# Graph aggregation, linear attention and top-two expert feed-forward layer

A Trainium2 kernel in Tile, and a series of changes to it. Each change is traced through the code, then its result is given.

Edges are taken in tiles of 128: `make_U` gathers rows with one-hot matmuls, `make_V` sums edges that share a source, and `scatter` adds the rows by accumulating indirect DMA into four DRAM accumulators `acc_d`. Attention results wait in `mix_d`; `collect` sums `mix_d` and the accumulators into one of five `zrs` buffers, and `enter` normalises that tile of 512 tokens, computes router logits and scatters its rows by expert. `fetch`, `turn`, `layer1`, `turn2` and `layer2` then run the experts tile by tile. A `Plan` heap resumes Python generators in order of a made-up time, which fixes the order in which instructions are emitted. In the last phase `tc.manual_schedule(engines=ORDERED)` makes Pool, DVE, PE and Activation keep that order, while Tile adds the semaphores and the slot waits.

## The inputs

The reference program's inputs, by name, type and shape:

~~~text
x: float32 [12500, 256]
src: int32 [200000]
dst: int32 [200000]
edge_weight: float32 [200000]
L0_gnn_W: float32 [256, 256]
L0_gnn_b: float32 [256]
L0_mix_Wq: float32 [256, 256]
L0_mix_Wkv: float32 [512, 256]
L0_mix_Wproj: float32 [256, 256]
L0_mix_bproj: float32 [256]
L0_ffn_Wg: float32 [256, 8]
L0_ffn_bg: float32 [8]
L0_ffn_bias: float32 [8]
L0_ffn_W1: float32 [8, 256, 512]
L0_ffn_b1: float32 [8, 512]
L0_ffn_W2: float32 [8, 512, 256]
L0_ffn_b2: float32 [8, 256]
~~~

## The kernel

This version passes the check below. Parts that the changes do not touch are left out, as marked.

~~~python
import heapq
from contextlib import ExitStack
import concourse.bass as bass
import concourse.tile as tile
from concourse import mybir
from concourse.masks import make_identity
from concourse._compat import with_exitstack
F32 = mybir.dt.float32
F32R = mybir.dt.float32r
BF16 = mybir.dt.bfloat16
I32 = mybir.dt.int32
I16 = mybir.dt.int16
AF = mybir.ActivationFunctionType
ALU = mybir.AluOpType
AX = mybir.AxisListType
ET = mybir.EngineType
PSUM = bass.MemoryType.PSUM
DRAM = bass.MemoryType.DRAM
SYNC = mybir.DependencyInfo(mybir.DependencyClass.Sync, mybir.DependencyReason.DATA)
ORDERED = {ET.Pool, ET.DVE, ET.PE, ET.Activation}
P = 128
EPS = 1e-5
S = 4
TB = S * P
G = 8
NA = 4
RAMP = (0, 8, 24, 52)
EARLY = [-94, 10, 40, 75, 125]
FRONT, SCALE, MIX, WEIGHTS = 43.0, 1 / 40, 18.5, 10.0
XIN = 3
DEEP = 3
FIRST, LEAD, FAR = -40.0, 30.0, 13.0
ENTER, AHEAD, PART, SCHED, ZRS = 12.5, 6.0, 1.1, 0.12, 5
FULL = True
HOT, SPL, UB = 0, 1, 4
RB = 4
RSQRT = float(0x5F3759DF)
LOW = -1e30
class Plan:
    def __init__(self):
        self.heap, self.n, self.now = [], 0, 0.0
    def at(self, t, f):
        heapq.heappush(self.heap, (t, self.n, f))
        self.n += 1
    def follow(self, g, t0, scale=1.0, then=None):
        def step():
            try:
                t = next(g)
            except StopIteration:
                if then:
                    then()
                return
            self.at(t0 + scale * t, step)
        self.at(t0, step)
    def sequence(self, items):
        items = list(items)
        def go(i):
            if i < len(items):
                t, scale, g = items[i]
                self.follow(g, max(t, self.now), scale, lambda: go(i + 1))
        self.at(items[0][0], lambda: go(0))
    def run(self, until):
        while self.heap and self.heap[0][0] < until:
            self.now, _, f = heapq.heappop(self.heap)
            f()
class Turns:
    def __init__(self, n):
        self.n = n
    def take(self, t, k=1):
        while self.n < k:
            t += 0.5
            yield t
        self.n -= k
        return t
    def give(self, k=1):
        self.n += k
# ... lines 77 to 98 left out
):
    nc = tc.nc
    N, D = x.shape
    E = src.shape[0]
    NE, _, FF = W1.shape
    KC = D // P
    FC = FF // P
    H, HD = 8, D // 8
    NB = -(-N // TB)
    TE = E // P
    tail = E - TE * P
    NT = TE + (1 if tail else 0)
    NG = -(-NT // G)
    assert D == 2 * P and N % S == 0 and HD == 32
    def width(b):
        return min(TB, N - b * TB) // S
    def rows(t, b):
        w = width(b)
        return t[b * TB : b * TB + S * w, :].rearrange("(p s) d -> p s d", s=S)
    def row_bcast(v, n=None, off=0):
        n = n or v.shape[0]
        return bass.AP(tensor=v.tensor, offset=v.offset + off, ap=[[0, P], [1, n]])
    def f32(t):
        return t.bitcast(F32)
    def split(h, l, v):
        nc.scalar.copy(h, v)
        nc.vector.tensor_sub(l, v, f32(h))
    def products(ps, terms, first=True, last=True):
        for j, (a, b) in enumerate(terms):
            nc.tensor.matmul(
                ps, a, b, start=first and j == 0, stop=last and j == len(terms) - 1
            )
    dram = ctx.enter_context(tc.tile_pool(name="dram", bufs=1, space=DRAM))
    const = ctx.enter_context(tc.tile_pool(name="const", bufs=1))
    hw_d = dram.tile([N + P, D], F32, name="hw_d")
    acc_d = [dram.tile([N + P, D], F32, name=f"acc{a}_d") for a in range(NA)]
    mix_d = dram.tile([N, D], F32, name="mix_d")
    q_d = dram.tile([N, D], F32, name="q_d")
    ident = const.tile([P, P], F32, name="ident")
    make_identity(nc, ident)
    def rsqrt_steps(rs, ve, t, w):
        nc.vector.tensor_scalar(
            t[:w].bitcast(I32), ve[:w].bitcast(I32), 1, None, op0=ALU.arith_shift_right
        )
        yield
# ... lines 144 to 157 left out
    def layernorm_steps(pool, v, w):
        st = pool.tile([P, S, 6], F32, name="ln_st")
        mv = pool.tile([P, S, 2], F32, name="ln_mv")
        for s in range(S):
            nc.vector.bn_stats(st[:w, s], v[:w, s])
            if s:
                nc.vector.bn_aggr(mv[:w, s - 1], st[:w, s - 1])
            yield
        nc.vector.bn_aggr(mv[:w, S - 1], st[:w, S - 1])
        yield
        ve = pool.tile([P, S], F32, name="ln_ve")
        nc.vector.tensor_scalar(ve[:w], mv[:w, :, 1], EPS, None, op0=ALU.add)
        yield
        rs = pool.tile([P, S], F32, name="ln_rs")
        t = pool.tile([P, S], F32, name="ln_t")
        yield from rsqrt_steps(rs, ve, t, w)
        for s in range(S):
            if s % 2 == 0:
                yield
            nc.vector.tensor_scalar(
                v[:w, s], v[:w, s], mv[:w, s, 0:1], rs[:w, s : s + 1],
                op0=ALU.subtract, op1=ALU.mult,
            )
    edge = ExitStack()
    ed = edge.enter_context(tc.tile_pool(name="ed", bufs=2, side="right"))
    pse = edge.enter_context(tc.tile_pool(name="pse", bufs=2, space=PSUM))
    mixing = ExitStack()
    mx = mixing.enter_context(tc.tile_pool(name="mx", bufs=1, side="right"))
    front = ExitStack()
    wts = front.enter_context(tc.tile_pool(name="wts", bufs=1))
    fr = front.enter_context(tc.tile_pool(name="fr", bufs=1))
    src_f = ed.tile([P, NG * G], F32, name="src_f", bufs=1)
    w_t = ed.tile([P, NG * G], F32, name="w_t", bufs=1)
    astray = ed.tile([P, TE // P + 2], F32, name="astray", bufs=1)
    nc.gpsimd.memset(astray, 0.0)
    def need(g):
        return min(NB, (G * P * g * N // E + P + P // 2) // TB + 1)
    xin = {}
    def load_x(b):
        xin[b] = fr.tile([P, S, D], F32, name="xin", bufs=XIN)
        nc.sync.dma_start(xin[b][: width(b)], rows(x, b))
    load_x(0)
    wg_raw = fr.tile([P, KC, D], F32, name="wraw", bufs=5)
    nc.scalar.dma_start(wg_raw, gnn_W.rearrange("(kc p) o -> p kc o", p=P))
    first_i = ed.tile([1, NG], I32, name="first_i", bufs=1)
# ... lines 203 to 206 left out
    EP = max(p for p in range(1, P + 1) if E % p == 0)
    ends_d = [dram.tile([E], I16, name=f"{v}16_d") for v in ("src", "dst")]
    wide = []
    for v in (src, dst):
        wide.append(fr.tile([EP, E // EP], I32, name="wide", bufs=2))
# ... lines 212 to 214 left out
    def narrow():
        for v, to in zip(wide, ends_d):
            n = fr.tile([EP, E // EP], I16, name="narrow", bufs=2)
            nc.vector.tensor_copy(n, v)
            nc.scalar.dma_start(to.rearrange("(p e) -> p e", p=EP), n)
    pts, pms = Turns(1), Turns(2)
    CH = P
    def load_table(j):
        t0 = j * CH
        n = min(CH, TE - t0)
        raw = []
        for a, (v, dt) in enumerate(((src, I32), (dst, I32), (edge_weight, F32))):
            r = ed.tile([CH, P], dt, name=f"raw{a}", bufs=1)
            nc.sync.dma_start(
                r[:n], v[t0 * P : (t0 + n) * P].rearrange("(t e) -> t e", e=P)
            )
            raw.append(r)
        return raw, t0, n
    def find_astray(rel, total=None):
        under = ed.tile([P, CH], F32, name="under", bufs=1)
        n, m = rel.shape
        nc.vector.tensor_scalar(under[:n, :m], rel, 0.0, None, op0=ALU.is_lt)
        nc.vector.scalar_tensor_tensor(
            rel, rel, float(P) - 0.5, under[:n, :m], op0=ALU.is_gt, op1=ALU.add,
            **({} if total is None else dict(accum_out=total)),
        )
    def table(j, raw, t0, n):
        g0 = t0 // G
        t = 0.0
        for a, to in enumerate((src_f, None, w_t)):
            f = raw[a]
            if a < 2:
                f = ed.tile([CH, P], F32, name="rawf", bufs=1)
                nc.vector.tensor_copy(f[:n], raw[a][:n])
            t = yield from pts.take(t)
            pt = pse.tile([P, TB], F32, name="pt", bufs=1)
            nc.tensor.transpose(pt[:, :n], f[:n], ident[:n, :n])
            t += 1
            yield t
            if a == 1:
                rel = ed.tile([P, CH], F32, name="rel", bufs=1)
                whole = n // G * G
                nc.vector.tensor_sub(
                    rel[:, :whole].rearrange("p (g k) -> p g k", k=G),
                    pt[:, :whole].rearrange("p (g k) -> p g k", k=G),
                    first_bc[:, g0 : g0 + whole // G].unsqueeze(2).to_broadcast(
                        [P, whole // G, G]
                    ),
                )
                if whole < n:
                    g = g0 + whole // G
                    nc.vector.tensor_sub(
                        rel[:, whole:n],
                        pt[:, whole:n],
                        first_bc[:, g : g + 1].to_broadcast([P, n - whole]),
                    )
                find_astray(rel[:, :n], astray[:, j : j + 1])
            else:
                nc.vector.tensor_copy(to[:, t0 : t0 + n], pt[:, :n])
            pts.give()
            t += 1
            yield t
# ... lines 277 to 279 left out
    tail_i = ed.tile([P, 2], I32, name="tail_i", bufs=1)
    tail_f = ed.tile([P, 2], F32, name="tail_f", bufs=1)
# ... lines 282 to 291 left out
    whw = [wts.tile([P, KC, D], F32R, name=f"whw{i}") for i in range(2)]
    split(whw[0], whw[1], wg_raw)
    wk = [wts.tile([P, KC, D], F32R, name=f"wk{i}") for i in range(2)]
    wvT = wts.tile([P, KC, D], F32, name="wvT")
    wqT = [wts.tile([P, KC, D], F32R, name=f"wqT{i}") for i in range(2)]
    wpT = wts.tile([P, KC, D], F32, name="wpT")
    others = []
    for v, to in ((Wkv[:D], wk), (Wq, wqT), (Wkv[D:], wvT), (Wproj, wpT)):
        raw = fr.tile([P, KC, D], F32, name="wraw", bufs=5)
        nc.scalar.dma_start(raw, v.rearrange("(oc p) c -> p oc c", p=P))
        others.append((raw, to))
    def other_weights():
        t = 0.0
        for raw, to in others:
            for kc in range(KC):
                t = yield from pts.take(t)
                pt = pse.tile([P, TB], F32, name="pt", bufs=1)
# ... lines 309 to 319 left out
    NP = max(p for p in range(1, P + 1) if N % p == 0)
    PIECES = N // NP // 4
    assert N == NP * PIECES * 4
    zero = fr.tile([P, 4, D], F32, name="zero")
    nc.gpsimd.memset(zero, 0.0)
    bias = fr.tile([P, 4, D], F32, name="bias")
    b_in = fr.tile([P, 2, D], F32, name="b_in")
    nc.scalar.dma_start(b_in[:, 0], row_bcast(gnn_b))
    nc.scalar.dma_start(b_in[:, 1], row_bcast(bproj))
    inits = []
    def init_acc(a):
        nc.sync.dma_start(acc_d[a][N:, :], zero[:, 0])
        for i in range(PIECES):
            def piece(t):
                r = t[:N, :].rearrange("(p r) d -> p r d", p=NP)
                return r[:, 4 * i : 4 * i + 4]
            of = piece(x) if a == 0 else (bias if a == 1 else zero)[:NP]
            ins = nc.sync.dma_start(piece(acc_d[a]), of).ins
            inits.append(ins)
            if len(inits) > DEEP:
                tc.add_manual_dep(ins, inits[-1 - DEEP].name, SYNC, reason="pace")
            yield i
    nc.sync.dma_start(hw_d[N:, :], zero[:, 0])
    first_f = ed.tile([1, NG], F32, name="first_f", bufs=1)
    cap = ed.tile([1, NG], F32, name="cap", bufs=1)
    first_bc = ed.tile([P, NG], F32, name="first_bc", bufs=1)
    row_of = ed.tile([P, NG], F32, name="row_of", bufs=1)
    upto = ed.tile([P, P], F32, name="upto", bufs=1)
    spare = ed.tile([P, 1], F32, name="spare", bufs=1)
    lane = const.tile([P, 1], F32, name="lane")
    one_col = const.tile([P, 1], F32, name="one_col")
    nc.gpsimd.memset(one_col, 1.0)
    def tables():
        g = 0
        while g < NG:
            e = g
            while e < NG and need(e) == need(g):
                e += 1
            nc.gpsimd.memset(cap[:, g:e], float(N if need(g) == NB else need(g) * TB - P))
            g = e
        nc.vector.tensor_tensor(first_f, first_i, cap, op=ALU.min)
        nc.vector.tensor_copy(first_i, first_f)
        one_row = ed.tile([1, P], F32, name="one_row", bufs=1)
        nc.gpsimd.memset(one_row, 1.0)
        pt = pse.tile([P, TB], F32, name="pt", bufs=1)
        nc.tensor.matmul(pt[:, :NG], one_row, first_f, start=True, stop=True)
        nc.vector.tensor_copy(first_bc, pt[:, :NG])
        lane_i = ed.tile([P, 1], I32, name="lane_i", bufs=1)
        nc.gpsimd.iota(lane_i, pattern=[[0, 1]], base=0, channel_multiplier=1)
        nc.vector.tensor_copy(lane, lane_i)
        nc.vector.tensor_scalar(row_of, first_bc, lane, None, op0=ALU.add)
        nc.gpsimd.memset(upto, 1.0)
        nc.gpsimd.affine_select(
            out=upto, in_=upto, compare_op=ALU.is_ge, fill=0.0, base=0,
            pattern=[[-1, P]], channel_multiplier=1,
        )
        spare_i = ed.tile([P, 1], I32, name="spare_i", bufs=1)
        nc.gpsimd.iota(spare_i, pattern=[[0, 1]], base=N, channel_multiplier=1)
        nc.vector.tensor_copy(spare, spare_i)
        for _ in table(0, *raw0):
            pass
        if tail:
            nc.vector.tensor_copy(tail_f[:tail], tail_i[:tail])
            nc.vector.tensor_copy(src_f[:tail, TE : TE + 1], tail_f[:tail, 0:1])
            nc.vector.tensor_sub(
                tail_f[:tail, 1:2], tail_f[:tail, 1:2], first_bc[:tail, NG - 1 : NG]
            )
            j = astray.shape[1] - 1
            find_astray(tail_f[:tail, 1:2], astray[:tail, j : j + 1])
    ksum_p = wts.tile([P, 2, D], F32, name="ksum_p")
    nc.gpsimd.memset(ksum_p, 0.0)
    pctx = pse.tile([P, KC, D], F32, name="pctx", bufs=1)
    normed, done = set(), [0]
    def norm_steps(b):
        t = 0.0
        while b not in xin:
            t += 0.5
            yield t
        for _ in layernorm_steps(fr, xin[b], width(b)):
            t += 0.5
            yield t
        normed.add(b)
    def front_steps(b):
# ... lines 403 to 408 left out
        xh = fr.tile([P, KC, TB], F32R, name="xh")
        xl = fr.tile([P, KC, TB], F32R, name="xl")
        for kc in range(KC):
            t = yield from pts.take(t)
            pt = pse.tile([P, TB], F32, name="pt", bufs=1)
# ... lines 414 to 425 left out
        def product(s0, wt):
            ps = pse.tile([P, 2, D], F32, name="pm")
# ... lines 428 to 438 left out
        hwb = fr.tile([P, S, D], F32, name="hwb")
# ... lines 440 to 457 left out
        qb = fr.tile([P, S, D], F32, name="qb")
# ... lines 459 to 463 left out
        for i in range(len(queue) + 2):
# ... lines 465 to 467 left out
            if 0 <= i - 1 < len(queue):
                s0, wt = queue[i - 1]
                ps, ex = flow.pop(i - 1)
                if wt is wk:
                    to = fr.tile([P, 2, D], F32, name="kt")
# ... lines 473 to 479 left out
            if i < len(queue):
                ps = flow[i][0]
                ex = fr.tile([P, 2, D], F32, name="ex", bufs=2)
# ... lines 483 to 501 left out
    mixw = [mx.tile([P, KC, D], F32R, name=f"mixw{i}") for i in range(2)]
    ksum = mx.tile([P, D], F32, name="ksum")
    def contexts():
        t = 0.0
        t = yield from pms.take(t, 2)
        ones = fr.tile([P, P], F32, name="ones")
        nc.vector.memset(ones, 1.0)
        pk = pse.tile([P, D], F32, name="pm")
        for s in range(2):
            nc.tensor.matmul(pk, ones, ksum_p[:, s], start=s == 0, stop=s == 1)
        kx = fr.tile([P, KC, D], F32, name="kx")
# ... lines 513 to 516 left out
        pT = pse.tile([P, KC, KC, P], F32, name="pm")
# ... lines 518 to 522 left out
        kxT = fr.tile([P, KC, KC, P], F32, name="kxT")
# ... lines 524 to 526 left out
        pc = pse.tile([P, KC, P], F32, name="pm")
# ... lines 528 to 535 left out
        cs = fr.tile([P, KC, P], F32, name="cs")
# ... lines 537 to 542 left out
        pT = pse.tile([P, KC, P], F32, name="pm")
# ... lines 544 to 547 left out
        cT = fr.tile([P, KC, P], F32, name="cT")
# ... lines 549 to 551 left out
        pM = pse.tile([P, KC, D], F32, name="pm")
# ... lines 553 to 558 left out
    def mix_load(b):
        w = width(b)
        qb = mx.tile([P, S, D], F32, name="qin", bufs=2)
        nc.sync.dma_start(qb[:w], rows(q_d, b))
        return qb
    mixin = {}
    def mix_steps(b):
        w = width(b)
        qb = mixin.pop(b)
        xb = mx.tile([P, S, D], F32, name="mb", bufs=2)
        t = 0.0
        den = mx.tile([P, S, H], F32, name="den")
        for s0 in range(0, S, 2):
            s2 = slice(s0, s0 + 2)
            qk = mx.tile([P, 2, D], F32, name="eq")
# ... lines 574 to 597 left out
        qh = mx.tile([P, KC, TB], F32R, name="qh")
        ql = mx.tile([P, KC, TB], F32R, name="ql")
        for kc in range(KC):
            t = yield from pts.take(t)
            pt = pse.tile([P, TB], F32, name="pt", bufs=1)
# ... lines 603 to 614 left out
        for s0 in range(0, S, 2):
            t = yield from pms.take(t)
            po = pse.tile([P, 2, D], F32, name="pm")
# ... lines 618 to 633 left out
    def group_load(g):
# ... lines 635 to 643 left out
        raw = ed.tile([P, D], F32, name="win")
# ... lines 645 to 647 left out
        sb = ed.tile([P, G * P], I16, name="sbc", bufs=3)
        db = ed.tile([P, G * P], I16, name="dbc", bufs=3)
# ... lines 650 to 654 left out
    def group_split(g):
        h = ed.tile([P, D], F32R, name="winh")
        l = ed.tile([P, D], F32R, name="winl")
        split(h, l, wins[g])
        wins[g] = h, l
    def group_hot(g):
        hot = ed.tile([P, G * P], F32R, name="hot")
        nc.vector.tensor_scalar(
            hot, dbcs.pop(g), row_of[:, g : g + 1], None, op0=ALU.is_equal
        )
        hots[g] = hot
    def parts_of(t):
        return tail if t == TE else P
    equal, us, vs, idxs, cnts = {}, {}, {}, {}, {}
    def prepare(t):
        n = parts_of(t)
        eq = ed.tile([P, P], F32, name="eqm", bufs=10)
        k = t % G
        if t % 4 == 0:
            cnts[t // 4] = ed.tile([P, 4], F32, name="cnt", bufs=4)
            if t + 4 > TE:
                nc.vector.memset(cnts[t // 4], 0.0)
        nc.vector.scalar_tensor_tensor(
            eq[:n, :n], sbcs[t // G][:n, k * P : k * P + n], src_f[:n, t : t + 1],
            upto[:n, :n], op0=ALU.is_equal, op1=ALU.mult, accum_out=cnts[t // 4][:n, t % 4 : t % 4 + 1],
        )
        equal[t] = eq
    def index(q):
        t0, t1 = 4 * q, min(4 * q + 4, NT)
        m = t1 - t0
        to = ed.tile([P, 4], F32, name="to")
        idx = ed.tile([P, 4], I32, name="idx", bufs=4)
        nc.vector.tensor_scalar(
            to[:, :m], src_f[:, t0:t1], -1.0, spare, op0=ALU.mult, op1=ALU.add
        )
        nc.vector.scalar_tensor_tensor(
            to[:, :m], cnts.pop(q)[:, :m], 1.5, to[:, :m], op0=ALU.is_gt, op1=ALU.mult
        )
        nc.vector.tensor_add(idx[:, :m], to[:, :m], src_f[:, t0:t1])
        idxs[q] = idx
    def pair(t2):
        return [t for t in (2 * t2, 2 * t2 + 1) if t < NT]
    def make_U(t2):
        pu = pse.tile([P, 2, D], F32, name="pu")
        for t in pair(t2):
            g = t // G
            e = slice(t % G * P, t % G * P + P)
            products(pu[:, t % 2], [(hots[g][:, e], wins[g][i]) for i in range(2)])
        us[t2] = pu
    def weigh(t2):
        pu = us[t2]
        u = ed.tile([P, 2, D], F32, name="uw", bufs=3)
        for t in pair(t2):
            nc.scalar.activation(u[:, t % 2], pu[:, t % 2], AF.Copy, scale=w_t[:, t : t + 1])
        us[t2] = u
    def make_V(t2):
        pv = pse.tile([P, 2, D], F32, name="pv")
        u = us.pop(t2)
        for t in pair(t2):
            n = parts_of(t)
            nc.tensor.matmul(
                pv[:n, t % 2], equal.pop(t)[:n, :n], u[:n, t % 2], start=True, stop=True
            )
        vs[t2] = pv
    def scatter(t2):
        u = ed.tile([P, 2, D], F32, name="u", bufs=UB)
        pv = vs.pop(t2)
        ts = pair(t2)
        n = min(parts_of(t) for t in ts)
        if n == P:
            nc.scalar.copy(u[:, : len(ts)], pv[:, : len(ts)])
        else:
            for t in ts:
                nc.scalar.copy(u[: parts_of(t), t % 2], pv[: parts_of(t), t % 2])
        for t in ts:
            n = parts_of(t)
            nc.gpsimd.indirect_dma_start(
                out=acc_d[acc_of(t)],
                out_offset=bass.IndirectOffsetOnAxis(
                    ap=idxs[t // 4][:n, t % 4 : t % 4 + 1], axis=0
                ),
                in_=u[:n, t % 2],
                in_offset=None,
                compute_op=ALU.add,
            )
    def acc_of(t):
        return t % sum(t >= r for r in RAMP)
    plan = Plan()
    kv_ready = []
    def other():
        nc.vector.tensor_add(
            bias, *(b_in[:, i : i + 1].to_broadcast([P, 4, D]) for i in range(2))
        )
        yield from other_weights()
        kv_ready.append(1)
    NTAB = -(-TE // CH)
    CAP = N + P
    R = D + 1 + NE
    ZR = D + 16
    NO_TOKEN = 1 << 20
    NMAX = 64
    xs_d = dram.tile([NE * CAP + P, R], F32, name="xs_d")
    wgs = const.tile([P, KC, NE], F32, name="wgs")
    gb = const.tile([P, 2, NE], F32, name="gb")
    behind = const.tile([P, NE], F32, name="behind")
    below = const.tile([1, NE, NE], F32, name="below")
    ones = const.tile([P, P], BF16, name="ones")
    tri = const.tile([P, P], BF16, name="tri")
    tok0 = const.tile([P, S], I32, name="tok0")
    first = const.tile([P, NE], F32, name="first")
    base = const.tile([P, NE], F32, name="base")
    took = const.tile([1, NE], F32, name="took")
    slot = const.tile([1, NMAX], F32, name="slot")
    padrow = const.tile([P, R], F32, name="padrow")
    dot = const.tile([1, 1], F32, name="dot")
    def ffn_constants():
# ... lines 771 to 774 left out
        def ramp(to, pattern, base):
            i = const.tile(list(to.shape), I32, name="ramp_" + to.name)
            nc.gpsimd.iota(i, pattern=pattern, base=base, channel_multiplier=0)
            nc.vector.tensor_copy(to, i)
# ... lines 779 to 798 left out
    def early_weights():
        front.close()
        fw = ctx.enter_context(tc.tile_pool(name="fw", bufs=1))
        for n in ("w1h", "w1l"):
            weights[n] = fw.tile([P, NE, KC, FF], F32R, name=n)
        weights["w2h"] = fw.tile([P, NE, FC, D], F32R, name="w2h")
        t = 0.0
        for e in range(NE):
            for W, n in ((W1, "w1"), (W2, "w2")):
                v = mx.tile([P, 2, KC * FF // 2], F32, name="stage", bufs=2)
# ... lines 809 to 818 left out
                for i in range(2):
                    t += 1
                    yield t + 2
                    if l is False:
                        nc.scalar.copy(h[:, i], v[:, i])
                    else:
                        split(h[:, i], l[:, i], v[:, i])
        weights["early"] = True
    after_mix = ExitStack()
    zrs = []
    def more_weights():
        t = 0.0
        while "early" not in weights:
            t += 1
            yield t
        mixing.close()
        early = ctx.enter_context(tc.tile_pool(name="early", bufs=1))
        stage = after_mix.enter_context(tc.tile_pool(name="stage", bufs=1, side="right"))
        w2l = weights["w2l"] = early.tile([P, NE, FC, D], F32R, name="w2l")
        for b in range(2):
            zrs.append(early.tile([P, S, ZR], F32, name=f"zr{b}"))
            nc.sync.dma_start(zrs[b][: width(b), :, :D], rows(mix_d, b))
        for e in range(NE):
            for k in range(0, FC, 2):
                v = stage.tile([P, 2, D], F32, name="stage")
                nc.sync.dma_start(
                    v, W2[e, k * P : (k + 2) * P].rearrange("(fc p) d -> p fc d", p=P)
                )
                t += 1.5
                yield t + 2
                nc.vector.tensor_sub(
                    w2l[:, e, k : k + 2], v, f32(weights["w2h"][:, e, k : k + 2])
                )
    plan.follow(init_acc(0), -91.0, 50.0 / PIECES)
    for a in range(1, NA):
        t0 = RAMP[a - 1] - 4
        plan.follow(init_acc(a), t0, (RAMP[a] - 4 - t0) / PIECES)
    plan.follow(other(), -84.0, 0.5)
    def start(b):
        if b < len(EARLY):
            return EARLY[b]
        return EARLY[-1] + FRONT * (b + 1 - len(EARLY))
    def scale(b):
        return SCALE * (start(b + 1) - start(b)) if b else 1.0
# ... lines 863 to 867 left out
    for j in range(1, NTAB):
        t0 = CH * j - 60.0
        def go(j=j, t0=t0):
            g = table(j, *load_table(j))
            plan.follow(g, t0 + 4.0, 2.0)
        plan.at(t0, go)
    MIXS = start(NB - 1) + FRONT + 8
    plan.follow(contexts(), MIXS, 1.0, lambda: plan.follow(early_weights(), plan.now, WEIGHTS))
    for b in range(NB):
        def pre(b=b):
            mixin[b] = mix_load(b)
# ... lines 879 to 884 left out
    total_i = const.tile([1, 1], I32, name="total_i")
    def count_astray():
        some = ed.tile([P, 1], F32, name="some", bufs=1)
        nc.vector.tensor_reduce(some, astray, axis=AX.X, op=ALU.add)
        pt = pse.tile([P, TB], F32, name="pt", bufs=1)
        nc.tensor.matmul(pt[:1, :1], some, one_col, start=True, stop=True)
        nc.vector.tensor_copy(total_i, pt[:1, :1])
    plan.at(NT - 20.0, count_astray)
    NPAIR = -(-NT // 2)
# ... lines 894 to 899 left out
            def run(f):
                if p >= 0:
                    plan.run(now + f)
# ... lines 903 to 926 left out
    def astray_tile(off, g, n):
        sc = ed.tile([P, 3], I32, name="ends")
# ... lines 929 to 932 left out
        wc = ed.tile([P, 1], F32, name="weight")
        nc.sync.dma_start(wc[:n], edge_weight[bass.ds(off, n)].rearrange("(p o) -> p o", o=1))
        ef = ed.tile([P, 3], F32, name="ends_f")
# ... lines 936 to 939 left out
        rows_of = ed.tile([P, 2, D], F32, name="uw", bufs=3)
# ... lines 941 to 947 left out
        pt = pse.tile([P, TB], F32, name="pt", bufs=1)
        nc.tensor.transpose(pt[:, :n], ef[:n, 0:1].to_broadcast([n, P]), ident[:n, :n])
        eq = ed.tile([P, P], F32, name="eqm", bufs=10)
        cn = ed.tile([P, 4], F32, name="cnt", bufs=4)
        nc.vector.scalar_tensor_tensor(
            eq[:n, :n], pt[:n, :n], ef[:n, 0:1], upto[:n, :n],
            op0=ALU.is_equal, op1=ALU.mult, accum_out=cn[:n, 0:1],
        )
        to = ed.tile([P, 4], F32, name="to")
        nc.vector.tensor_scalar(
            to[:n, :1], ef[:n, 0:1], -1.0, spare[:n], op0=ALU.mult, op1=ALU.add
        )
        nc.vector.scalar_tensor_tensor(
            to[:n, :1], cn[:n, :1], 1.5, to[:n, :1], op0=ALU.is_gt, op1=ALU.mult
        )
        nc.vector.tensor_add(sc[:n, 2:], to[:n, :1], ef[:n, 0:1])
        pv = pse.tile([P, 2, D], F32, name="pv")
        nc.tensor.matmul(pv[:n, 0], eq[:n, :n], rows_of[:n, 1], start=True, stop=True)
        u = ed.tile([P, 2, D], F32, name="u", bufs=UB)
        nc.scalar.copy(u[:n, 0], pv[:n, 0])
        nc.gpsimd.indirect_dma_start(
            out=acc_d[0],
            out_offset=bass.IndirectOffsetOnAxis(ap=sc[:n, 2:], axis=0),
# ... lines 971 to 978 left out
    with tc.If(many > 0):
# ... lines 980 to 982 left out
        for t in range((NG - 1) * G, NT):
            astray_tile(t * P, NG - 1, parts_of(t))
    after_mix.close()
    edge.close()
    fl = ctx.enter_context(tc.tile_pool(name="fl", bufs=1))
    b1s = fl.tile([P, NE, FF], F32, name="b1s")
    b2s = fl.tile([P, NE, D], F32, name="b2s")
    fe = ctx.enter_context(tc.tile_pool(name="fe", bufs=2))
    ft = ctx.enter_context(tc.tile_pool(name="ft", bufs=2))
    psp = ctx.enter_context(tc.tile_pool(name="psp", bufs=2, space=PSUM))
    w1h, w1l, w2h, w2l = (weights[n] for n in ("w1h", "w1l", "w2h", "w2l"))
    zrs += [fe.tile([P, S, ZR], F32, name=f"zr{b}", bufs=1) for b in range(2, ZRS)]
    def biases():
        t = 0.0
        for v, to, name in ((b1, b1s, "h"), (b2, b2s, "y")):
            b_in = ft.tile([P, to.shape[2]], F32, name=name, **({"bufs": 1} if name == "y" else {}))
            nc.scalar.dma_start(b_in[:NE], v)
            for e in range(NE):
                t += 1
                yield t
                pb = psp.tile([P, FF], F32, name="ph")
                pb = pb[:, : to.shape[2]]
                nc.tensor.matmul(
                    pb, ident[:NE, e : e + 1].to_broadcast([NE, P]), b_in[:NE],
                    start=True, stop=True,
                )
                nc.scalar.copy(to[:, e], pb)
    plan = Plan()
    groups = {}
    def members(*k):
        return groups.setdefault(k, [])
    loaded, counts, pls = {}, {}, {}
    def add_part(zr, a, b):
        spacer()
        nc.gpsimd.dma_start(
            zr[: width(b), :, :D], rows(acc_d[a], b), accum_op=ALU.add
        )
    def collect(b):
        w = width(b)
        n = b if b < 2 else b + 2
        zr = loaded[b] = zrs[n % ZRS]
        if b >= 2:
            nc.sync.dma_start(zr[:w, :, :D], rows(mix_d, b))
            for a in range(NA):
                yield (a + 1) * PART
                add_part(zr, a, b)
            return
        other = zrs[n + 2]
        half = NA // 2
        nc.sync.dma_start(other[:w, :, :D], rows(acc_d[half], b))
        for a in range(half):
            yield 0.2 * a
            add_part(zr, a, b)
            if half + 1 + a < NA:
                yield 0.2 * a + 0.1
                add_part(other, half + 1 + a, b)
        for s in range(0, S, 2):
            yield 0.5
            s2 = slice(s, s + 2)
            nc.vector.tensor_add(zr[:w, s2, :D], zr[:w, s2, :D], other[:w, s2, :D])
    def spacer():
        nc.gpsimd.memset(dot, 0.0)
    def scatter_rows(c, rows_of, idx):
        spacer()
        ins = nc.gpsimd.indirect_dma_start(
            out=xs_d,
            out_offset=bass.IndirectOffsetOnAxis(ap=idx, axis=0),
            in_=rows_of,
            in_offset=None,
        ).ins
        for g in ("rows", "tiles"):
            tc.declare_no_dep(ins, group=g, reason="rows of their own")
        tc.add_to_no_dep_group("rows", ins)
        members("rows", c).append(ins)
    def enter(b, c):
# ... lines 1058 to 1060 left out
        t = 0.0
        ins = nc.sync.dma_start(rows(out, b), xb[:w]).ins
        tc.declare_no_dep(ins, group="add", reason="rows of tokens that no earlier tile has")
        members("init", c).append(ins)
        nc.vector.tensor_scalar(
            zr[:w].bitcast(I32)[:, :, D], tok0[:w], b * TB, None, op0=ALU.add
        )
        for _ in layernorm_steps(fe, xb, w):
            t += 0.25
            yield t
        if b == 0 or b >= 2:
            pls[0] = psp.tile([P, 2, S * NE], F32, name="pl", bufs=1)
        pl = pls[0][:, b % 2]
        zTs = {}
        def logits(s0):
            for s in range(2):
                for kc in range(KC):
                    nc.tensor.matmul(
                        pl[:w, (s0 + s) * NE : (s0 + s + 1) * NE],
                        zTs[s0][:, kc, s * w : (s + 1) * w],
                        wgs[:, kc],
                        start=kc == 0,
                        stop=kc == KC - 1,
                    )
        for s0 in range(0, S, 2):
            t += 0.75
            yield t
            if s0:
                logits(s0 - 2)
            zTs[s0] = fe.tile([P, KC, 2 * P], F32, name="zT", bufs=1)
            pt = psp.tile([P, KC, 2 * P], F32, name="pt")
            for kc in range(KC):
                for s in range(2):
                    nc.tensor.transpose(
                        pt[:, kc, s * w : (s + 1) * w],
                        zr[:w, s0 + s, kc * P : (kc + 1) * P],
                        ident[:w, :w],
                    )
            nc.scalar.copy(zTs[s0][:, :, : 2 * w], pt[:, :, : 2 * w])
        t += 0.75
        yield t
# ... lines 1102 to 1104 left out
        lg = fe.tile([P, S, NE], F32, name="lg")
# ... lines 1106 to 1110 left out
        def spread(v):
            return v[:w].unsqueeze(2).to_broadcast([w, S, NE])
        rev = behind[:w].unsqueeze(1).to_broadcast([w, S, NE])
        v = fe.tile([P, 2, S], F32, name="v")
        oh = fe.tile([P, 2, S, NE], F32, name="oh")
        am = fe.tile([P, S], F32, name="am")
        cur = lg
        for k in range(2):
# ... lines 1119 to 1134 left out
            if k == 0:
                t += 0.25
                yield t
                cur = fe.tile([P, S, NE], F32, name="lg2")
# ... lines 1139 to 1143 left out
        M = fe.tile([P, S, NE], BF16, name="M")
        nc.vector.tensor_add(M[:w], oh[:w, 0], oh[:w, 1])
        dv = fe.tile([P, S], F32, name="dv")
# ... lines 1147 to 1150 left out
        pp = psp.tile([P, TB], F32, name="pt")
# ... lines 1152 to 1164 left out
        wt = fe.tile([P, 2, S], F32, name="wt")
# ... lines 1166 to 1168 left out
        dest = fe.tile([P, S, NE], F32, name="dest")
# ... lines 1170 to 1176 left out
        if b + 1 == ends[c]:
            counts[c] = fe.tile([1, NE], F32, name="count", bufs=4)
            nc.vector.tensor_sub(counts[c], base[0:1], first[0:1])
            begin_schedule(c)
        sel = fe.tile([P, 2, S, NE], F32, name="sel")
# ... lines 1182 to 1187 left out
        to = fe.tile([P, 2, S], F32, name="to")
# ... lines 1189 to 1194 left out
        idx = fe.tile([P, 2, S], I32, name="idx", bufs=3)
# ... lines 1196 to 1206 left out
    def schedule(c, n, last):
        def new(name, shape=(1, NE), dt=F32):
            return fe.tile(list(shape), dt, name="sch_" + name, bufs=1)
        def bc(v, shape, axis):
            return v.unsqueeze(axis).to_broadcast(shape)
        cnt = counts.pop(c)
# ... lines 1213 to 1250 left out
        tab = fe.tile([1, 2, n], I32, name="tab", bufs=6)
# ... lines 1252 to 1278 left out
    def fetch(q):
# ... lines 1280 to 1288 left out
        z = ft.tile([P, R], F32, name="z", bufs=3)
# ... lines 1290 to 1292 left out
        for x in members("rows", c):
            tc.add_manual_dep(ins, x.name, SYNC, reason="its rows")
        tc.add_to_no_dep_group("tiles", ins)
        live[q] = dict(z=z)
    def turn(q):
        d = live[q]
        z = d.pop("z")
        pt = psp.tile([P, TB], F32, name="pt")
# ... lines 1301 to 1304 left out
        d["zh"] = ft.tile([P, KC * P], F32R, name="zh")
        d["zl"] = ft.tile([P, KC * P], F32R, name="zl")
        split(d["zh"], d["zl"], pt[:, : KC * P])
        d["meta"] = ft.tile([P, 1 + NE], F32, name="meta", bufs=8)
        nc.vector.tensor_copy(d["meta"], z[:, D:R])
    def of(v, e):
        return v[:, bass.ds(e, 1)].rearrange("p a f -> p (a f)")
    def layer(ps, h, l, wh, wl, e, n):
        products(
            ps,
            [
                (a[:, k * P : (k + 1) * P], of(v[:, :, k], e))
                for k in range(n)
                for a, v in ((h, wh), (h, wl), (l, wh))
            ],
        )
    def layer1(q):
# ... lines 1322 to 1331 left out
        ph = psp.tile([P, FF], F32, name="ph")
        layer(ph, d["zh"], d["zl"], w1h, w1l, e, KC)
        d["h"] = ft.tile([P, FF], F32, name="h")
        nc.vector.tensor_add(d["h"], ph, of(b1s, e))
    def turn2(q):
        d = live[q]
        pT = psp.tile([P, FF], F32, name="pT")
# ... lines 1339 to 1342 left out
        d["hh"] = ft.tile([P, FF], F32R, name="hh")
        d["hl"] = ft.tile([P, FF], F32R, name="hl")
# ... lines 1345 to 1349 left out
    def layer2(q):
# ... lines 1351 to 1353 left out
        py = psp.tile([P, D], F32, name="py", bufs=1)
        layer(py, d["hh"], d["hl"], w2h, w2l, e, FC)
        y = ft.tile([P, D], F32, name="y", bufs=1)
        nc.vector.tensor_add(y, py, of(b2s, e))
        y2 = ft.tile([P, D], F32, name="y2", bufs=3)
# ... lines 1359 to 1373 left out
        for x in members("init", c):
            tc.add_manual_dep(ins, x.name, SYNC, reason="its rows start as x")
        for x in adds[-2:]:
            tc.add_manual_dep(ins, x.name, SYNC, reason="adds to the same rows")
# ... lines 1378 to 1380 left out
    NC = len(ends)
# ... lines 1382 to 1393 left out
    def finished(b):
        c = chunk_of[b]
        unfinished[c] -= 1
        if unfinished[c]:
            return
        if c == NC - 1:
            pi = fl.tile([P, NE], I32, name="pad_i")
            nc.vector.tensor_scalar(pi, base, lane, None, op0=ALU.add)
            for e in range(NE):
                scatter_rows(c, padrow, pi[:, e : e + 1])
        entered.add(c)
    def begin_schedule(c):
        n = upto_tile[c] - (upto_tile[c - 1] if c else 0)
        if n:
            g = schedule(c, n, c == NC - 1)
            plan.follow(((SCHED if c else 0.01) * i for i, _ in enumerate(g, 1)), plan.now)
    def begin(b):
        t0, sc, ss = (FIRST + 0.01 * b, 1.0, 0.5) if b < 2 else (2 * S * b - LEAD, 1.0, 1.0)
        def when(t):
            return t0 + sc * min(t, ENTER) + ss * max(t - ENTER, 0.0)
        plan.follow(collect(b), t0 - (1.0 if b < 2 else FAR if b == 2 else AHEAD))
        def go():
            plan.follow(
                (when(t) - t0 for t in enter(b, chunk_of[b])), t0, 1.0, lambda: finished(b)
            )
        plan.at(t0, go)
    for b in range(NB):
        begin(b)
    plan.follow(biases(), FIRST + 1.0, 0.7)
    NTILE = upto_tile[-1]
    with tc.manual_schedule(engines=ORDERED):
        while not (slots and 0 in entered):
            plan.run(plan.heap[0][0] + 0.001)
        for q in range(NTILE + 5):
            if q < NTILE:
                fetch(q)
            if 0 <= q - 3 < NTILE:
                layer1(q - 3)
            plan.run(q + 0.25)
            if 0 <= q - 2 < NTILE:
                turn(q - 2)
# ... lines 1435 to 1441 left out
_INS = [
# ... lines 1443 to 1446 left out
_OUTS = [((12500, 256), "float32")]
def kernel(**inputs):
# ... lines 1449 to 1455 left out
    for name in _INS:
        a = _np.ascontiguousarray(inputs[name])
        arrays[f"in_{name}_dram"] = a
        args.append(
            nc.dram_tensor(
# ... lines 1461 to 1463 left out
    for i, (shape, dtype) in enumerate(_OUTS):
        dt = _mybir.dt.from_np(_np.dtype(dtype))
        args.append(nc.dram_tensor(f"out_{i}_dram", shape, dt, kind="ExternalOutput").ap())
# ... lines 1467 to 1472 left out
~~~

## The check

Each version is built for the chip and then run in the instruction-level simulator with its race detector on. The run must end, and the outputs must be finite and agree with the reference within bounds. A version can fail by a data race (a PSUM bank conflict among them), a semaphore race, a deadlock, NaN or inf, wrong values, a read of memory that it has not written, or a refusal by the build. The simulator fills memory that was never written with NaN and refuses most reads of bytes that still belong to an earlier tile. Tile gives a tile its slot at its first write; tiles of one tag take their slots in the order in which the code first writes them, while other ready work may be reordered; a deadlock over slots is found when the kernel is built.

## Change 1, to the kernel above

~~~diff
--- before.py
+++ after.py
@@ -26,10 +26,12 @@
 NA = 4
 RAMP = (0, 8, 24, 52)
 EARLY = [-94, 10, 40, 75, 125]
-FRONT, SCALE, MIX, WEIGHTS = 43.0, 1 / 40, 18.5, 10.0
+FRONT, SCALE, MIX, WEIGHTS = 43.0, 1 / 40, 17.5, 10.0
 XIN = 3
 DEEP = 3
-FIRST, LEAD, FAR = -40.0, 30.0, 13.0
+ENTERS = ((-19.5, 1.0, 0.5), (-17.5, 1.0, 0.5), (-5.5, 0.5, 0.5), (2.0, 0.7, 0.6), (6.5, 0.8, 0.8))
+COLLECTS = ((-21.0, 1.0), (-20.999, 1.0), (-20.8, 0.2), (-13.0, 1.8), (0.5, 1.0))
+LEAD, B1S, B2S, W2S, SCH0 = 30.0, -20.0, -3.0, 1.5, 0.1
 ENTER, AHEAD, PART, SCHED, ZRS = 12.5, 6.0, 1.1, 0.12, 5
 FULL = True
 HOT, SPL, UB = 0, 1, 4
@@ -827,27 +829,32 @@
     after_mix = ExitStack()
     zrs = []
     def more_weights():
-        t = 0.0
+        t, turn = 0.0, []
         while "early" not in weights:
             t += 1
             yield t
         mixing.close()
         early = ctx.enter_context(tc.tile_pool(name="early", bufs=1))
-        stage = after_mix.enter_context(tc.tile_pool(name="stage", bufs=1, side="right"))
+        stage = after_mix.enter_context(tc.tile_pool(name="stage", bufs=2, side="right"))
         w2l = weights["w2l"] = early.tile([P, NE, FC, D], F32R, name="w2l")
         for b in range(2):
             zrs.append(early.tile([P, S, ZR], F32, name=f"zr{b}"))
             nc.sync.dma_start(zrs[b][: width(b), :, :D], rows(mix_d, b))
         for e in range(NE):
-            for k in range(0, FC, 2):
-                v = stage.tile([P, 2, D], F32, name="stage")
-                nc.sync.dma_start(
-                    v, W2[e, k * P : (k + 2) * P].rearrange("(fc p) d -> p fc d", p=P)
-                )
-                t += 1.5
-                yield t + 2
+            for k in range(FC):
+                turn.append((e, k))
+        vs = {}
+        for i in range(len(turn) + 1):
+            if i < len(turn):
+                e, k = turn[i]
+                v = vs[i] = stage.tile([P, D], F32, name="stage")
+                nc.sync.dma_start(v, W2[e, k * P : (k + 1) * P])
+            t += W2S
+            yield t
+            if i >= 1:
+                e, k = turn[i - 1]
                 nc.vector.tensor_sub(
-                    w2l[:, e, k : k + 2], v, f32(weights["w2h"][:, e, k : k + 2])
+                    w2l[:, e, k], vs.pop(i - 1), f32(weights["w2h"][:, e, k])
                 )
     plan.follow(init_acc(0), -91.0, 50.0 / PIECES)
     for a in range(1, NA):
@@ -992,21 +999,18 @@
     psp = ctx.enter_context(tc.tile_pool(name="psp", bufs=2, space=PSUM))
     w1h, w1l, w2h, w2l = (weights[n] for n in ("w1h", "w1l", "w2h", "w2l"))
     zrs += [fe.tile([P, S, ZR], F32, name=f"zr{b}", bufs=1) for b in range(2, ZRS)]
-    def biases():
-        t = 0.0
-        for v, to, name in ((b1, b1s, "h"), (b2, b2s, "y")):
-            b_in = ft.tile([P, to.shape[2]], F32, name=name, **({"bufs": 1} if name == "y" else {}))
-            nc.scalar.dma_start(b_in[:NE], v)
-            for e in range(NE):
-                t += 1
-                yield t
-                pb = psp.tile([P, FF], F32, name="ph")
-                pb = pb[:, : to.shape[2]]
-                nc.tensor.matmul(
-                    pb, ident[:NE, e : e + 1].to_broadcast([NE, P]), b_in[:NE],
-                    start=True, stop=True,
-                )
-                nc.scalar.copy(to[:, e], pb)
+    def bias(v, to, pool, name):
+        b_in = pool.tile([P, to.shape[2]], F32, name=name, bufs=1)
+        nc.scalar.dma_start(b_in[:NE], v)
+        for e in range(NE):
+            yield e
+            pb = psp.tile([P, FF], F32, name="ph")
+            pb = pb[:, : to.shape[2]]
+            nc.tensor.matmul(
+                pb, ident[:NE, e : e + 1].to_broadcast([NE, P]), b_in[:NE],
+                start=True, stop=True,
+            )
+            nc.scalar.copy(to[:, e], pb)
     plan = Plan()
     groups = {}
     def members(*k):
@@ -1019,15 +1023,15 @@
         )
     def collect(b):
         w = width(b)
-        n = b if b < 2 else b + 2
-        zr = loaded[b] = zrs[n % ZRS]
+        ring = (0, 1, 4, 2, 3)
+        zr = loaded[b] = zrs[ring[b % ZRS]]
         if b >= 2:
             nc.sync.dma_start(zr[:w, :, :D], rows(mix_d, b))
             for a in range(NA):
                 yield (a + 1) * PART
                 add_part(zr, a, b)
             return
-        other = zrs[n + 2]
+        other = zrs[b + 2]
         half = NA // 2
         nc.sync.dma_start(other[:w, :, :D], rows(acc_d[half], b))
         for a in range(half):
@@ -1087,7 +1091,10 @@
             yield t
             if s0:
                 logits(s0 - 2)
-            zTs[s0] = fe.tile([P, KC, 2 * P], F32, name="zT", bufs=1)
+            if b < 2:
+                zTs[s0] = ft.tile([P, FF], F32, name="h").rearrange("p (k t) -> p k t", k=KC)
+            else:
+                zTs[s0] = fe.tile([P, KC, 2 * P], F32, name="zT", bufs=1)
             pt = psp.tile([P, KC, 2 * P], F32, name="pt")
             for kc in range(KC):
                 for s in range(2):
@@ -1402,16 +1409,31 @@
             for e in range(NE):
                 scatter_rows(c, padrow, pi[:, e : e + 1])
         entered.add(c)
+    waiting = []
     def begin_schedule(c):
+        waiting.append(c)
+        if len(waiting) == 1:
+            next_schedule()
+    def next_schedule():
+        c = waiting[0]
         n = upto_tile[c] - (upto_tile[c - 1] if c else 0)
+        def done():
+            waiting.pop(0)
+            if waiting:
+                next_schedule()
         if n:
             g = schedule(c, n, c == NC - 1)
-            plan.follow(((SCHED if c else 0.01) * i for i, _ in enumerate(g, 1)), plan.now)
+            plan.follow(((SCHED if c else SCH0) * i for i, _ in enumerate(g, 1)), plan.now, 1.0, done)
+        else:
+            done()
     def begin(b):
-        t0, sc, ss = (FIRST + 0.01 * b, 1.0, 0.5) if b < 2 else (2 * S * b - LEAD, 1.0, 1.0)
+        t0, sc, ss = ENTERS[b] if b < len(ENTERS) else (2 * S * b - LEAD, 1.0, 1.0)
         def when(t):
             return t0 + sc * min(t, ENTER) + ss * max(t - ENTER, 0.0)
-        plan.follow(collect(b), t0 - (1.0 if b < 2 else FAR if b == 2 else AHEAD))
+        if b < len(COLLECTS):
+            plan.follow(collect(b), *COLLECTS[b])
+        else:
+            plan.follow(collect(b), t0 - AHEAD)
         def go():
             plan.follow(
                 (when(t) - t0 for t in enter(b, chunk_of[b])), t0, 1.0, lambda: finished(b)
@@ -1419,7 +1441,8 @@
         plan.at(t0, go)
     for b in range(NB):
         begin(b)
-    plan.follow(biases(), FIRST + 1.0, 0.7)
+    plan.follow(bias(b1, b1s, fe, "zT"), B1S, 0.01)
+    plan.follow(bias(b2, b2s, ft, "y"), B2S, 0.1)
     NTILE = upto_tile[-1]
     with tc.manual_schedule(engines=ORDERED):
         while not (slots and 0 in entered):
~~~

This change retimes the phases, splits `biases` into two `bias` generators, queues the `schedule` generators, reorders the `zrs` ring, halves the `stage` loads, and lets early `zT` tiles use tag `h`. Two things are to be checked: whether each `zrs` buffer is reloaded only after its previous contents are read, and whether tiles tagged `h` and `zT` are released without waiting on later instructions of an ordered engine.

`other = zrs[b + 2]` lends `zrs[2]` and `zrs[3]` to `collect(0)` and `collect(1)`, whose closing `tensor_add` comes at -20.5 and -20.499. The ring `(0, 1, 4, 2, 3)` gives these buffers to tiles 3 and 4, loaded at -13.0 and 0.5. From tile 5 on, `collect(b)` starts at 8b - 36. The kernel's steady state reloads a buffer 34 units after its `enter` starts. For tiles 0 to 4, 34 units end at 3.75, 5.75, 11.5, 23.65 and 33.7; the reloads come at 4, 12, 20, 28 and 36. Every reload is emitted after the reads.

`bias(b1, b1s, fe, "zT")` emits its matmuls from -20.0, 0.01 apart; the next `zT` belongs to `enter(2)`, after -5.5. From there starts lie 7.5, 4.5, 3.5 and then 8 apart, on clocks never faster, while one `enter` spans 1.5 units of its clock from first `zT` to the `yield` after its loop.

Tag `h` has two slots. `enter(1)` follows `enter(0)` by 2.0, so the matmuls freeing each slot are emitted earlier. `layer1` first runs at `q` = 3.

Verdict: it passes the check.

Result: the version passed the check.

## Change 2, on top of change 1

~~~diff
--- before.py
+++ after.py
@@ -1091,10 +1091,7 @@
             yield t
             if s0:
                 logits(s0 - 2)
-            if b < 2:
-                zTs[s0] = ft.tile([P, FF], F32, name="h").rearrange("p (k t) -> p k t", k=KC)
-            else:
-                zTs[s0] = fe.tile([P, KC, 2 * P], F32, name="zT", bufs=1)
+            zTs[s0] = fe.tile([P, KC, 2 * P], F32, name="zT", bufs=1)
             pt = psp.tile([P, KC, 2 * P], F32, name="pt")
             for kc in range(KC):
                 for s in range(2):
~~~

This change makes `enter` allocate `zTs[s0]` from the single-buffered `zT` tag of `fe` for every token tile, instead of using `h` for the first two. Two things are to be checked: whether each `zT` tile's last `logits` read can run before the next `zT` tile is written, and whether the `b1` staging tile in `zT` is released before `enter` writes there.

Inside `enter`, `logits(s0 - 2)` is emitted before the next `zTs[s0]` is allocated and copied. The Activation copy into the second `zT` therefore waits for PE matmuls that stand earlier in the order, and these wait for the earlier copy. Between calls, an `enter` passes the `yield` after its loop 1.5 units of its clock after its first `zT`. `enter(0)` and `enter(1)` share one clock and start at -19.5 and -17.5, so `enter(0)` resumes for its last group 0.5 before `enter(1)` writes `zT`. Later starts lie 12, 7.5, 4.5, 3.5 and then 8 apart; only `enter(2)` runs on a faster clock than its predecessor, and at scale 0.5 for at most `ENTER` units it gains no more than 6.25 of the 12. One slot is enough.

`bias(b1, b1s, fe, "zT")` takes the slot at -20.0 and emits matmul `e` at -20.0 + 0.01e. `b_in[:NE]` bounds `NE` by 128 partitions, so the last falls no later than -18.73. `layernorm_steps` prints eight yields of 0.25 each and 0.75 follows, so the first `zT` of `enter(0)` cannot precede -16.75. The staging tile's readers are all earlier instructions.

Verdict: it passes the check.

Result: the version passed the check.

## Change 3, on top of change 1

~~~diff
--- before.py
+++ after.py
@@ -1430,8 +1430,8 @@
         t0, sc, ss = ENTERS[b] if b < len(ENTERS) else (2 * S * b - LEAD, 1.0, 1.0)
         def when(t):
             return t0 + sc * min(t, ENTER) + ss * max(t - ENTER, 0.0)
-        if b < len(COLLECTS):
-            plan.follow(collect(b), *COLLECTS[b])
+        if b < 4:
+            plan.follow(collect(b), ENTERS[0][0] - 1.0 + 0.002 * b, 1.0 if b < 2 else 0.2)
         else:
             plan.follow(collect(b), t0 - AHEAD)
         def go():
~~~

This change starts `collect` for the first four token tiles within a few thousandths of a plan unit, in place of the times in `COLLECTS`. Two things are to be checked: whether token tile 2's partial sums are all added into `zrs[4]` before `enter` reads it, and whether `collect(0)` finishes with `zrs[2]` as `other` before `collect(3)` loads `mix_d` there.

`collect(2)` starts at -20.496 and loads `zrs[4]`, its entry in the ring `(0, 1, 4, 2, 3)`. With scale 0.2 and `PART` 1.1, its four `add_part` calls come at -20.276, -20.056, -19.836 and -19.616. `enter(2)` starts at -5.5, and no other early tile uses `zrs[4]`, so tile 2 is complete when it is read.

`collect(0)` starts at -20.5 and loads `acc_d[2]` into `zrs[2]`, its `other`. It adds `acc_d[3]` there at -20.4 and reads the buffer with `nc.vector.tensor_add` at -20.0. `collect(3)` starts at -20.5 + 0.006 = -20.494, and its buffer is also `zrs[2]`. Its `nc.sync.dma_start(zr[:w, :, :D], rows(mix_d, b))` is emitted between that load and that read.

Tile keeps the accesses in emission order, so nothing races, but the `acc_d[2]` sums are overwritten. At -20.0 tile 0 receives tile 3's `mix_d` rows with tile 3's sums from `acc_d[0]` and `acc_d[1]`. Tile 3 in turn keeps tile 0's `acc_d[3]` rows. Both tiles leave with wrong tokens.

Verdict: it gives wrong values.

Result: the version gave wrong values.

~~~text
output 0 (12500, 256): relative error 2.021e-01 (under 2e-2 is asked for); farthest at (462, 146): -3.1572327613830566 for 3.943295955657959
~~~

## Change 4, to the kernel above

~~~diff
--- before.py
+++ after.py
@@ -1011,7 +1011,7 @@
     groups = {}
     def members(*k):
         return groups.setdefault(k, [])
-    loaded, counts, pls = {}, {}, {}
+    loaded, counts = {}, {}
     def add_part(zr, a, b):
         spacer()
         nc.gpsimd.dma_start(
@@ -1068,9 +1068,7 @@
         for _ in layernorm_steps(fe, xb, w):
             t += 0.25
             yield t
-        if b == 0 or b >= 2:
-            pls[0] = psp.tile([P, 2, S * NE], F32, name="pl", bufs=1)
-        pl = pls[0][:, b % 2]
+        pl = psp.tile([P, S * NE], F32, name="pl", bufs=1)
         zTs = {}
         def logits(s0):
             for s in range(2):
~~~

This change gives every call of `enter` its own single-buffered `pl` tile of shape `[P, S * NE]`, where the first two token tiles shared one. Two things are to be checked: whether the columns that `logits` writes match those read from `pl`, and whether `enter(0)`'s last access to its `pl` can precede `enter(1)`'s first write in the TensorE order.

`logits` writes `pl[:w, (s0 + s) * NE : (s0 + s + 1) * NE]` with `s0 + s` from 0 to 3, which is `S * NE` columns. The view `pls[0][:, b % 2]` had shape `[P, S * NE]`, and so has the new tile. The columns keep their meaning.

`enter(0)` and `enter(1)` start at `FIRST` and `FIRST` + 0.01 on one clock, so each step of tile 1 follows the same step of tile 0. PE receives, in this order: tile 0's first transposes, tile 1's first transposes, tile 0's `logits(0)`, tile 0's second transposes, tile 1's `logits(0)`. Tile 0's columns for `s0 = 2` come after the loop, because the loop calls only `logits(s0 - 2)`.

Tag `pl` has one slot, taken by tile 0's `logits(0)`. Tile 1's `logits(0)` waits for it, and it is freed only after tile 0's second group, which stands behind tile 1's `logits(0)` on ordered PE. That second group also needs a copy into `zT`, whose one slot tile 1's first `zT` holds until the same blocked matmul. Neither can start.

Verdict: it deadlocks.

Result: the version deadlocked.

~~~text
DeadlockException: Deadlock detected!
Tile pl_29997 (needed by I-30029, InstMatmult from kernel.py::1076) is waiting for a slot of tag 'pl' (without tag= or offset=, a tile's tag is its name) of pool 'psp' (bufs=1); all of that tag's slots are held by pl_29994.
Tile zT_30022 (needed by I-30028, InstTensorCopy from kernel.py::1097) is waiting for a slot of tag 'zT' (without tag= or offset=, a tile's tag is its name) of pool 'fe' (bufs=1); all of that tag's slots are held by zT_30008.
If the tiles on a line above must be live at the same time, raise bufs= for their tag or give some of them another tag.
  line 1465, in kernel: with _tile.TileContext(nc) as tc:
~~~
